# A change to a kernel

A Trainium2 kernel in raw Bass. Each change is traced through the code before it is run; then its result is given, and at the end why.

## The inputs

From the reference program:

~~~python
kernel_name = 'mk_perceiver_d2_seqx_r4_9baca3'
~~~

The reference program's inputs, by name, type and shape:

~~~text
x: float32 [1, 128, 256]
ctx_1024: float32 [1, 12544, 256]
mask_BxSxS2_bf1: bool [1, 128, 12544]
L0_xattn_Wq: float32 [256, 256]
L0_xattn_Wkv: float32 [256, 512]
L0_xattn_Wo: float32 [256, 256]
L0_attn_Wq: float32 [256, 768]
L0_attn_Wk: float32 [256, 768]
L0_attn_Wv: float32 [256, 1536]
L0_attn_Wg: float32 [256, 1536]
L0_attn_Wo: float32 [1536, 256]
L0_attn_conv_q: float32 [768, 4]
L0_attn_conv_k: float32 [768, 4]
L0_attn_conv_v: float32 [1536, 4]
L0_attn_Wgk: float32 [256, 12]
L0_attn_Wb: float32 [256, 12]
L0_attn_b_b: float32 [12]
L0_attn_A_log: float32 [12]
L0_attn_dt_bias: float32 [12]
L0_attn_g_norm_weight: float32 [128]
L0_ffn_router_w: float32 [8, 256]
L0_ffn_router_b: float32 [8]
L0_ffn_expert_w: float32 [8, 256, 256]
L0_ffn_expert_b: float32 [8, 256]
L1_xattn_Wq: float32 [256, 256]
L1_xattn_bq: float32 [256]
L1_xattn_Wk: float32 [256, 256]
L1_xattn_bk: float32 [256]
L1_xattn_Wv: float32 [256, 256]
L1_xattn_bv: float32 [256]
L1_attn_Wqkv: float32 [768, 256]
L1_attn_Wout: float32 [256, 256]
L1_attn_Wgate: float32 [256, 256]
L1_attn_bgate: float32 [256]
L1_attn_decay_param: float32 [16]
L1_ffn_Wg: float32 [256, 8]
L1_ffn_bg: float32 [8]
L1_ffn_We: float32 [8, 256, 256]
L1_ffn_be: float32 [8, 256]
~~~

## The kernel

This version passes the check below. Parts that the changes do not touch are left out, as marked.

~~~python
from contextlib import ExitStack
import concourse.bass as bass
from concourse import mybir
F32 = mybir.dt.float32
BF16 = mybir.dt.bfloat16
U8 = mybir.dt.uint8
ALU = mybir.AluOpType
ACT = mybir.ActivationFunctionType
AX = mybir.AxisListType
P = 128
D = 256
DC = D // P
M = 12544
CT = 7
# ... lines 15 to 35 left out
NH, DK, DV = 12, 64, 128
# ... lines 37 to 40 left out
GH = 4
NG = NH // GH
LEVELS = (1, 2, 4, 8, 16, 32, 64)
MASKS = 1 + 3 * (len(LEVELS) - 1) + 3
E = 8
HL, DL = 16, 16
def build(nc, a, out):
# ... lines 48 to 50 left out
    def S(name):
        if name not in sems:
            sems[name] = nc.alloc_semaphore(name)
        return sems[name]
# ... lines 55 to 66 left out
    def nth(name):
        counts[name] = counts.get(name, 0) + 1
        return counts[name]
    def bc(ap, axis, shape):
        return ap.unsqueeze(axis).to_broadcast(shape)
    def wcols(w, c=DC):
        return w.rearrange("(c p) n -> p c n", c=c)
    def sb(st, name, shape, dt=F32):
        return st.enter_context(nc.sbuf_tensor(name, shape, dt))
    def running_maximum(dve, x, c, s, mx, top, run, reads, steps):
        dve.wait_ge(S("smread" + x), reads * (c + 1))
        dve.tensor_reduce(top[:], mx[:], AX.X, ALU.max).then_inc(S("maxstep" + x), 1)
# ... lines 79 to 81 left out
    with ctx:
        psum = ctx.enter_context(nc.psum_tensor("bank", [P, 8, 512], F32))
        bank = [psum[:, i, :] for i in range(8)]
# ... lines 85 to 87 left out
        ident = sb(keep, "ident", [P, P])
        identb = sb(keep, "identb", [P, P], BF16)
        onesb = sb(keep, "onesb", [P, P], BF16)
        tri = sb(keep, "tri", [P, P])
        below = sb(keep, "below", [P, P])
        mhalf = sb(keep, "mhalf", [P, NH])
        level = sb(keep, "level", [P, len(LEVELS) - 1, P])
        half = sb(keep, "half", [P, 2])
# ... lines 96 to 100 left out
        def ln_dve(dve, tag):
# ... lines 102 to 106 left out
            dve.tensor_scalar(xn[:], xres[:], mv[:, 0:1], rstd[:, 0:1], ALU.subtract, ALU.mult).then_inc(S(tag + "_xn"), 1)
            dve.wait_ge(S(tag + "_xn"), nth(tag + "_xn"))
        def ln_pool(pool, tag):
            pool.wait_ge(S(tag + "_var"), 1)
            pool.tensor_scalar(rstd[:], mv[:, 1:2], LN_EPS, None, ALU.add).then_inc(S(tag + "_rstd"), 1)
# ... lines 112 to 114 left out
        def ln_pe(pe, tag, b):
            pe.wait_ge(S(tag + "_xn"), 1)
            for k in range(DC):
                ins = pe.transpose(bank[b][:, k * P:(k + 1) * P], xn[:, k * P:(k + 1) * P], ident[:])
            ins.then_inc(S(tag + "_xnT"), 1)
        def spin(pe, b, n):
            for _ in range(n):
                pe.matmul(bank[b][:, 0:P], ident[:], ident[:], start=True, stop=True)
# ... lines 123 to 129 left out
        SQ = 32
# ... lines 131 to 148 left out
        vpair = sb(gw, "vpair", [P, TAPS * 2 * GH * P])
# ... lines 150 to 213 left out
        NQ = P // SQ
        BYDVE = (0, 1, 2, 3, 5)
        PE0 = (
            "p0", "p1", "p2", "p3", "p4", "p5", "p6", "K0", "K1", "R", "K2", "K3", "S0", "S1", "S2", "S3", "J0", "V0",
            "S4", "S5", "S6", "S7", "J1", "V1", "V2", "J2", "V3", "V4", "J3", "V5", "V6")
        LAST0 = (
            "p0", "p1", "p2", "p3", "p4", "p5", "p6", "X0", "X1", "R", "X2", "P0", "P1", "P2", "X3", "X4", "P3", "X5", "X6", "P4", "P5", "P6")
        ACT0 = (
            "O", "K0", "K1", "K2", "K3", "J0", "V0", "J1", "V1", "V2", "E0", "J2", "V3", "E1", "V4", "E2", "J3", "E3", "V5", "V6", "F0")
        DVE0 = (
            ("T0", "T1", "T2", "T3", "Y") + tuple(f"A{i}" for i in range(6)) + ("Z", "S0", "S1", "S2", "S3", "A6", "A7", "S4", "S5", "S6", "S7", "M0") +
# ... lines 225 to 230 left out
        def load_quarters(eng, tile, m, name):
            rows = m.rearrange("(i t) d -> t i d", t=SQ)
            for j in range(P // SQ):
                eng.dma_start(tile[j * SQ:(j + 1) * SQ], rows[:, :, j * QC:(j + 1) * QC]).then_inc(S(name), 16)
# ... lines 235 to 246 left out
        def turn_context(dve, k, c, s, n):
# ... lines 248 to 258 left out
            groups = slice(half * HG, (half + 1) * HG)
# ... lines 260 to 263 left out
        def load_permuted(sp, tile, m, name):
            rows = input_rows(m)
            for j in range(P // SQ):
                sp.dma_start(tile[j * SQ:(j + 1) * SQ], rows[j]).then_inc(S(name), 16)
# ... lines 268 to 272 left out
        def first_gpsimd(pool):
            pool.memset(mhalf[:], -0.5).then_inc(S("mhalf"), 1)
            pool.wait_ge(S("mhalf"), 1)
            pool.memset(ident[:], 0.0).then_inc(S("ident"), 1)
            pool.wait_ge(S("ident"), nth("ident"))
            pool.affine_select(out=ident[:], in_=ident[:], compare_op=ALU.not_equal, fill=1.0, base=0,
                                          pattern=[[-1, P]], channel_multiplier=1).then_inc(S("ident"), 1)
            pool.wait_ge(S("ident"), nth("ident"))
# ... lines 281 to 297 left out
        def first_tensor(pe):
            pe.wait_ge(S("ident"), 2)
# ... lines 300 to 325 left out
        with nc.Block(no_gpsimd_drain=True) as block:
            @block.gpsimd
            def _(pool):
                first_gpsimd(pool)
                pool.tensor_copy(identb[:], ident[:]).then_inc(S("identb"), 1)
# ... lines 331 to 333 left out
                pool.memset(tri[:], 1.0).then_inc(S("tri"), 1)
                pool.wait_ge(S("tri"), nth("tri"))
                pool.affine_select(out=tri[:], in_=tri[:], compare_op=ALU.is_ge, fill=0.0, base=0,
                                              pattern=[[1, P]], channel_multiplier=-1).then_inc(S("tri"), 1)
                pool.wait_ge(S("tri"), nth("tri"))
                pool.memset(below[:], 1.0).then_inc(S("below"), 1)
                pool.wait_ge(S("below"), nth("below"))
                pool.affine_select(out=below[:], in_=below[:], compare_op=ALU.is_gt, fill=0.0, base=0,
                                              pattern=[[-1, P]], channel_multiplier=1).then_inc(S("below"), 1)
                pool.wait_ge(S("below"), nth("below"))
                pool.memset(level[:], 0.0).then_inc(S("masks"), 1)
                pool.wait_ge(S("masks"), nth("masks"))
                for n, z in enumerate(LEVELS[:-1]):
                    v = level[:, n].rearrange("p (b u) -> p b u", u=2 * z)
# ... lines 348 to 363 left out
                def parts(c, k):
# ... lines 365 to 372 left out
                    pool.tensor_tensor(kh[:, 1, b], f, kh[:, 0, b], ALU.subtract).then_inc(S("k21"), 1)
                    pool.wait_ge(S("k21"), 4 * c + k + 1)
                    pool.tensor_tensor(f, f, kh[:, 0, b], ALU.subtract).then_inc(S("kr1"), 1)
                    pool.wait_ge(S("kr1"), 4 * c + k + 1)
                    pool.tensor_tensor(kh[:, 2, b], f, kh[:, 1, b], ALU.subtract).then_inc(S("k31"), 1)
# ... lines 378 to 431 left out
            def _(pe):
# ... lines 433 to 437 left out
                def side(op, c, s, n):
# ... lines 439 to 449 left out
                    elif op[0] == "W":
                        pe.wait_ge(S("raw1_in"), 144)
                        for i in range(DC):
                            for o in range(DC):
                                ins = pe.transpose(bank[OB][:, (i * DC + o) * P:(i * DC + o + 1) * P],
                                                   raw1[:, 0, o, i * P:(i + 1) * P], ident[:])
# ... lines 456 to 467 left out
                    elif op[0] == "S":
# ... lines 469 to 474 left out
                        r = slice(h % 2 * D0, (h % 2 + 1) * D0)
# ... lines 476 to 488 left out
                def turn_exps(c, s, t):
# ... lines 490 to 493 left out
                    for h in range(H0):
                        ins = pe.transpose(bank[SX[t % 4]][:, h * P:(h + 1) * P], sc0[:, s, h, t * P:(t + 1) * P], ident[:])
# ... lines 496 to 515 left out
                def turn(c):
                    pe.wait_ge(S("ots0"), c + 1)
                    pe.wait_ge(S("acc0"), 4 * c + 1)
                    for j in range(H0 // 2):
                        ins = pe.transpose(bank[OB][:, j * P:(j + 1) * P], ots0[:, j * P:(j + 1) * P], ident[:])
# ... lines 521 to 523 left out
                def step(c, s, n, plan=PE0):
# ... lines 525 to 527 left out
                    for op in plan:
                        k = int(op[1:] or 0)
                        if op[0] == "X":
# ... lines 531 to 533 left out
                        elif op[0] in "pR":
                            if isinstance(c, int) and c == 0:
                                continue
                            if op[0] == "R":
# ... lines 538 to 545 left out
            def _(dve):
                first_vector(dve)
                def side(op, c, s, n):
# ... lines 549 to 551 left out
                    elif op[0] == "S":
# ... lines 553 to 561 left out
                        dve.tensor_tensor_reduce(out=sc0[:, s, h, half * HCH:(half + 1) * HCH],
                                                 in0=bank[SX[k % 4]][:, 0:HCH],
                                                 in1=pen0[:, half * HCH:(half + 1) * HCH], scale=1.0,
                                                 scalar=LOWEST, op0=ALU.add, op1=ALU.max,
# ... lines 566 to 575 left out
                    elif op[0] == "M":
# ... lines 577 to 582 left out
                        dve.tensor_tensor(dm0[:, s], run0[:, 1 - s], run0[:, s], ALU.subtract).then_inc(S("dm0"), 1)
                def rescale(c, s):
                    dve.wait_ge(S("acc0"), 4 * c + 1)
                    dve.wait_ge(S("f0"), c + 1)
                    dve.tensor_tensor(acc0[:], acc0[:], bc(f0[:, s, :], 2, [P, H0, D0 + 1]), ALU.mult).then_inc(S("acc0"), 1)
                    for half in range(2):
                        dve.wait_ge(S("acc0"), 4 * c + 2 + half)
                        dve.tensor_tensor(acc0[:, :, D0], acc0[:, :, D0], den0[:, s, :, half],
                                          ALU.add).then_inc(S("acc0"), 1)
                    dve.wait_ge(S("ob0"), c + 1)
                    dve.tensor_tensor(acc0[:, :, 0:D0], acc0[:, :, 0:D0],
                                      bank[OB][:, 0:D].rearrange("p (h d) -> p h d", h=H0),
                                      ALU.add).then_inc(S("acc0"), 1)
                def penalty(c, s, n):
# ... lines 597 to 599 left out
                    dve.tensor_scalar(pen0[:], mask0[:, s], MASKED, -MASKED, ALU.mult,
                                      ALU.add).then_inc(S("pen0"), 1)
                penalty(0, 0, 0)
                dve.wait_ge(S("run0_lowest"), 1)
                def turn_exps(c, s, op):
# ... lines 605 to 610 left out
                    rows = sc0[i * SQ:(i + 1) * SQ, s].rearrange("q h (t u m) -> q u h t m", t=CT, u=NQ)
                    dve.transpose(pT0[j * SQ:(j + 1) * SQ, :, :, i * SQ:(i + 1) * SQ].rearrange("m t h q -> m h t q"),
                                  rows[:, j]).then_inc(S("turn0"), 1)
# ... lines 614 to 620 left out
                def step(c, s, n):
                    first = isinstance(c, int) and c == 0
                    for op in DVE0:
                        if op[0] == "A":
                            turn_exps(c, s, op)
                        elif op == "Z":
                            if not first:
                                rescale(c - 1, 1 - s)
                        elif op == "Y":
# ... lines 630 to 641 left out
            def _(act):
# ... lines 643 to 686 left out
                def exps(c, s, half, h):
                    cols = slice(half * HCH, (half + 1) * HCH)
# ... lines 689 to 718 left out
                steps(act, step, last)
        l0.close()
        gd = ExitStack()
        xpad = sb(gd, "xpad", [P, 2 * KB, P + TAPS - 1])
        cv = sb(gd, "cv", [P, CB, P])
        vp = vpair[:].rearrange("p (k s b t) -> p k s b t", k=TAPS, s=2, b=GH)
        spare0 = sb(gd, "spare0", [P, 1])
        gz = sb(gd, "gz", [P, 2 * NH])
        ge = sb(gd, "ge", [P, 2 * NH])
        gp = sb(gd, "gp", [P, NH])
        beta = sb(gd, "beta", [P, NH])
        gk = sb(gd, "gk", [P, NH])
        nk = sb(gd, "nk", [P, NH])
        ck = sb(gd, "ck", [P, NH])
        rk = sb(gd, "rk", [P, NH])
        tq = sb(gd, "tq", [P, NH])
        ss = sb(gd, "ss", [P, NH])
        sg = sb(gd, "sg", [P, NH, DV])
# ... lines 737 to 747 stand in the diff
        at = sb(gd, "at", [P, NH, P])
        oh = R
        oT = Ek
        GROUPS = ((KB, 4), (KB + 4, 2), (0, 4), (4, 2), (2 * KB, 4), (2 * KB + 4, 4), (2 * KB + 8, 4))
        GBANK = (0, 1, 2, 3, 6, 5, 6)
        PARTS = (0, 0, 2, 3, 5, 7, 9)
        DB, ZB, XB, SIDE = (4, 5, 6), (7, 0, 1), (4, 2, 3), (5, 6, 5)
        KP = (0, 0, 3)
        EBANK = (5, 6, 5, 6, 4, 2, 3, 4)
        EFREED = {2: 1, 3: 2, 7: 5}
        NL = len(LEVELS) - 2
        HALF = P // 2
        def hb(g):
# ... lines 761 to 766 stand in the diff
        def even_odd(tile, g):
            return tile[:, hb(g)].rearrange("p (j e) t -> p e j t", e=2)
        spent = []
        STILL = ("rms", "og", "on", "oT_psum", "oT", "ew0_in", "e0T_psum", "e0T", "x2_psum", "x2", "vscr_mid", "moe0rw_in")
        with nc.Block(no_gpsimd_drain=True) as block:
            @block.sync
            def _(sp):
                sp.dma_start(ew[:], a["L0_ffn_expert_w"].rearrange("e (c p) d -> p (e c) d", p=P)).then_inc(S("ew0_in"), 16)
                sp.dma_start(rwmoe0[:], a["L0_ffn_router_w"]).then_inc(S("moe0rw_in"), 16)
                sp.wait_ge(S("v1mid"), CT)
                sp.dma_start(vscr[NCH - 2].rearrange("p t w -> p (t w)"),
                             v1s[:, 0].rearrange("p t w -> p (t w)")).then_inc(S("vscr_mid"), 16)
                sp.wait_ge(S("vscr_mid"), 16)
            @block.vector
            def _(dve):
                dve.tensor_scalar(fl0[:], run0[:, 1], -MASKED / 2, None, ALU.is_gt).then_inc(S("o0step"), 1)
                dve.wait_ge(S("o0step"), nth("o0step"))
                dve.tensor_tensor(rd0[:], acc0[:, :, D0], fl0[:], ALU.mult).then_inc(S("o0step"), 1)
# ... lines 785 to 790 left out
                dve.tensor_tensor(o3, acc0[:, :, 0:D0], bc(rd0[:], 2, [P, H0, D0]), ALU.mult).then_inc(S("o0"), 1)
                dve.wait_ge(S("o0"), nth("o0"))
                dve.wait_ge(S("x1_psum"), 1)
                dve.tensor_tensor(xres[:], xres[:], bank[6][:, 0:D], ALU.add).then_inc(S("x1"), 1)
# ... lines 795 to 797 left out
                dve.tensor_tensor(gz[:], bank[7][:, 0:2 * NH], gbias[:], ALU.add).then_inc(S("gstep"), 1)
# ... lines 799 to 808 left out
                dve.tensor_scalar(ge[:], ge[:], 1.0, None, ALU.add).then_inc(S("ge1"), 1)
# ... lines 810 to 813 left out
                dve.tensor_tensor(gp[:], gp[:], ge[:, 0:NH], ALU.add).then_inc(S("gstep"), 1)
# ... lines 815 to 818 left out
                dve.tensor_tensor(R[:], bc(tri[:], 1, [P, NH, P]), bc(gk[:], 2, [P, NH, P]), ALU.mult).then_inc(S("R"), 1)
                for g in range(2):
                    b0, n = GROUPS[g]
                    dve.wait_ge(S("tap"), g + 1)
                    for j in range(TAPS - 1):
                        for b in range(b0, b0 + n):
                            ins = dve.scalar_tensor_tensor(out=cv[:, b], in0=xpad[:, b, j:j + P],
                                                           scalar=convw[:, b, j:j + 1], in1=cv[:, b],
                                                           op0=ALU.mult, op1=ALU.add)
                        if j == TAPS - 2:
                            ins.then_inc(S("conv"), 1)
                        else:
                            ins.then_inc(S("convstep"), 1)
                            dve.wait_ge(S("convstep"), nth("convstep"))
                dve.wait_ge(S("silu"), 2)
                dve.tensor_tensor(sq[:, 0:KB], cv[:, KB:2 * KB], cv[:, KB:2 * KB], ALU.mult).then_inc(S("sq"), 1)
                dve.wait_ge(S("n2k"), 1)
                dve.tensor_scalar(nk[:], bank[ZB[0]][:, 0:NH], 1e-6, None, ALU.add).then_inc(S("nk"), 1)
                dve.wait_ge(S("nk"), 1)
                dve.reciprocal(ck[:], nk[:]).then_inc(S("ck"), 1)
                dve.wait_ge(S("ck"), 1)
                dve.tensor_tensor(ck[:], ck[:], beta[:], ALU.mult).then_inc(S("ck"), 1)
                for g in range(NG):
                    dve.wait_ge(S("Ec"), g + 1)
# ... lines 843 to 851 stand in the diff
                    dve.wait_ge(S("vT"), g + 1)
# ... lines 853 to 866 stand in the diff
                    if n == NL:
                        query_rows(2)
                    for g in range(NG):
                        dve.wait_ge(S("XZ"), NG * (n - 1) + g + 1)
# ... lines 871 to 882 stand in the diff
                for g in range(NG):
                    values_rows(g)
                for g in range(NG):
                    dve.wait_ge(S("dmm"), g + 1)
                    dve.wait_ge(S("w"), g + 1)
                    dve.tensor_tensor(w[HALF:, hb(g)], w[HALF:, hb(g)], b4(ZB[g])[HALF:], ALU.subtract).then_inc(S("dl"), 1)
                dve.wait_ge(S("sgw"), 1)
                dve.wait_ge(S("tq"), 1)
                def normalised(g):
                    dve.wait_ge(S("og"), g + 1)
                    dve.wait_ge(S("rms"), g + 1)
                    dve.tensor_tensor(oh[:, hb(g)], oh[:, hb(g)], bc(ss[:, hb(g)], 2, [P, GH, DV]), ALU.mult).then_inc(S("on"), 1)
                for g in range(NG):
                    dve.wait_ge(S("osq"), g + 1)
                    dve.tensor_reduce(ss[:, hb(g)], Z[:, hb(g)], AX.X, ALU.add).then_inc(S("ss"), 1)
                    dve.wait_ge(S("ss"), 2 * g + 1)
                    dve.tensor_tensor(ss[:, hb(g)], ss[:, hb(g)], tq[:, hb(g)], ALU.add).then_inc(S("ss"), 1)
                    dve.tensor_tensor(oh[:, hb(g)], b4(XB[g]), sg[:, hb(g)], ALU.mult).then_inc(S("og"), 1)
                    if g:
                        normalised(g - 1)
                normalised(NG - 1)
                dve.wait_ge(S("x2_psum"), 1)
                dve.tensor_tensor(xres[:], xres[:], bank[SIDE[0]][:, 0:D], ALU.add).then_inc(S("x2"), 1)
                dve.wait_ge(S("x2"), nth("x2"))
            @block.scalar
            def _(act):
                def tap(g):
                    b0, n = GROUPS[g]
                    act.wait_ge(S("cproj"), g + 1)
                    act.copy(xpad[:, b0:b0 + n, TAPS - 1:], b4(GBANK[g])[:, 0:n])
# ... lines 913 to 916 left out
                def keep_rows(g):
                    b0, n = GROUPS[g]
                    act.wait_ge(S("cproj"), g + 1)
                    act.copy(xpad[:, b0:b0 + n, TAPS - 1:], b4(GBANK[g])[:, 0:n]).then_inc(S("qcopy"), 1)
# ... lines 921 to 935 left out
                def gate(g):
                    act.wait_ge(S("gproj"), g + 1)
                    act.activation(sg[:, hb(g)], b4(SIDE[g]), ACT.Silu).then_inc(S("sg"), 1)
# ... lines 939 to 969 left out
                for g in range(NG):
                    act.wait_ge(S("dsum"), g + 1)
                    act.activation(Ek[:, hb(g)], b4(DB[g]), ACT.Exp).then_inc(S("Ek"), 1)
                act.wait_ge(S("ck"), 2)
                for g in range(NG):
                    act.wait_ge(S("Ek"), g + 1)
                    for h in range(g * GH, (g + 1) * GH):
                        ins = act.activation(Ec[:, h], Ek[:, h], ACT.Copy, scale=ck[:, h:h + 1])
                    ins.then_inc(S("Ec"), 1)
# ... lines 979 to 986 left out
                for n in range(1, NL):
# ... lines 988 to 1003 left out
                for g in range(NG):
                    act.wait_ge(S("wmm"), g + 1)
                    act.copy(w[:, hb(g)], b4(XB[g])).then_inc(S("w"), 1)
                for g in range(NG):
                    act.wait_ge(S("zmm"), g + 1)
                    act.copy(Z[HALF:, hb(g)], b4(ZB[g])[HALF:]).then_inc(S("z"), 1)
                for g in range(NG):
                    act.wait_ge(S("omm"), g + 1)
                    act.activation(Z[:, hb(g)], b4(XB[g]), ACT.Square).then_inc(S("osq"), 1)
                def expert(i):
                    act.wait_ge(S("e0T_psum"), i + 1)
                    act.copy(eT0[:, :, i, :], bank[EBANK[i]][:].rearrange("p (k o) -> p k o", k=DC)).then_inc(S("e0T"), 1)
                for i in range(4):
                    expert(i)
                for g in range(NG):
                    act.wait_ge(S("oT_psum"), g + 1)
                    act.copy(oT[:, hb(g)], b4(ZB[g])).then_inc(S("oT"), 1)
                    if g == 0:
                        expert(4)
                        expert(5)
            @block.tensor
            def _(pe):
                def heads(g, b, lhs, rhs, name, transpose=False):
                    for j in range(GH):
                        h = g * GH + j
                        o = bank[b][:, j * P:(j + 1) * P]
# ... lines 1030 to 1035 stand in the diff
                        b = b0 + j
                        for k in range(DC):
                            ins = pe.matmul(bank[GBANK[g]][:, j * P:(j + 1) * P], Wc[:, k, b * P:(b + 1) * P], hT[:, k, :],
                                            start=(k == 0), stop=(k == DC - 1))
                    ins.then_inc(S("cproj"), 1)
                def gate(g):
                    for k in range(DC):
                        ins = pe.matmul(bank[SIDE[g]][:], hT[:, k, :], Wg[:, k, g * 512:(g + 1) * 512],
                                        start=(k == 0), stop=(k == DC - 1))
                    ins.then_inc(S("gproj"), 1)
                def norms(b, b0, name):
                    for k in range(KB):
                        ins = pe.matmul(bank[b][:, 2 * k:2 * k + 2], sq[:, b0 + k], half[:], start=True, stop=True)
                    ins.then_inc(S(name), 1)
                def against_keys(g, b, other, name):
                    for h in range(g * GH, (g + 1) * GH):
                        e, o = h % 2, g % 2 * D + h % GH // 2 * P
                        ins = pe.matmul(bank[b + e][:, o:o + P], cv[e * DK:(e + 1) * DK, KB + h // 2],
                                        cv[e * DK:(e + 1) * DK, other + h // 2], start=True, stop=True)
                    ins.then_inc(S(name), 1)
                def into_rows(g):
                    pe.wait_ge(S("oT"), g + 1)
                    for h in range(g * GH, (g + 1) * GH):
                        ins = pe.matmul(bank[SIDE[0]][:, 0:D], oT[:, h], Wo[:, h], start=(h == 0), stop=(h == NH - 1))
                    if g == NG - 1:
# ... lines 1061 to 1074 left out
                for k in range(DC):
                    ins = pe.transpose(bank[7][:, k * P:(k + 1) * P], o0[:, k * P:(k + 1) * P], ident[:])
                ins.then_inc(S("o0T_psum"), 1)
                pe.wait_ge(S("o0T"), 1)
                pe.wait_ge(S("wo0_in"), 16)
                for k in range(DC):
                    ins = pe.matmul(bank[6][:, 0:D], oT0[:, k, :], Wo0[:, k, :], start=(k == 0), stop=(k == DC - 1))
                ins.then_inc(S("x1_psum"), 1)
                for t in range(1, 4):
                    mid_values(t)
                ln_pe(pe, "ln1", 7)
                spin(pe, 3, 2)
                pe.wait_ge(S("ln1_hT"), 1)
                pe.wait_ge(S("gw_in"), 16 * GW_LOADS)
                for k in range(DC):
                    ins = pe.matmul(bank[7][:, 0:2 * NH], hT[:, k, :], Wgb[:, k, :], start=(k == 0), stop=(k == DC - 1))
                ins.then_inc(S("gates_psum"), 1)
                for g in range(4):
                    project(g)
                for t in range(4, CT):
                    mid_values(t)
                pe.wait_ge(S("R"), 1)
# ... lines 1097 to 1103 stand in the diff
                spin(pe, 2, 5)
                pe.wait_ge(S("sq"), 1)
                norms(ZB[0], 0, "n2k")
                for g in range(NG):
                    if g == 2:
                        pe.wait_ge(S("Ek"), 1)
                    against_keys(g, KP[g], KB, "KK")
                for g in range(2):
                    pe.wait_ge(S("Ek"), g + 2)
                    gate(g)
                for n in range(1, NL + 1):
                    for g in range(NG):
                        if n == 1:
                            if g == 1:
                                pe.wait_ge(S("sg"), 1)
                                gate(2)
                            if g == 2:
                                pe.wait_ge(S("sg"), 2)
                                project(4)
# ... lines 1123 to 1129 stand in the diff
                        norms(SIDE[0], KB, "n2q")
                    if n == NL:
                        pe.wait_ge(S("at"), 2)
                        against_keys(2, SIDE[0], 0, "KQ")
                    for g in range(NG):
                        pe.wait_ge(S("Z"), NG * (n - 1) + g + 1)
# ... lines 1136 to 1144 stand in the diff
                    if n == 2:
                        pe.wait_ge(S("vp"), PARTS[4])
                        project(6)
                    if n == 4:
                        pe.wait_ge(S("tq"), 1)
                        pe.wait_ge(S("vp"), PARTS[6])
                        against_keys(0, SIDE[0], 0, "KQ")
                        against_keys(1, SIDE[0], 0, "KQ")
                for g in range(NG):
                    if g < 2:
                        pe.wait_ge(S("at"), 3)
                    else:
                        pe.wait_ge(S("vt"), 1)
                    pe.wait_ge(S("silu"), 5 + g)
                    heads(g, SIDE[g], lambda h: cv[:, 2 * KB + h], None, "vT", True)
# ... lines 1160 to 1166 stand in the diff
                        h = g * GH + j
                        ins = pe.matmul(bank[ZB[g]][HALF:, j * P:(j + 1) * P], AT[0:HALF, h, HALF:], w[0:HALF, h, :],
                                        start=True, stop=True)
                    ins.then_inc(S("zmm"), 1)
                for g in range(NG):
# ... lines 1172 to 1178 stand in the diff
                    pe.wait_ge(S("dl"), g + 1)
                    heads(g, XB[g], lambda h: at[:, h], lambda h: w[:, h], "omm")
                def expert(i):
                    if i in (2, 3):
                        pe.wait_ge(S("e0T"), EFREED[i])
                    if EBANK[i] in XB and i < 7:
                        pe.wait_ge(S("og"), XB.index(EBANK[i]) + 1)
                    for k in range(DC):
                        for c in range(DC):
                            ins = pe.transpose(bank[EBANK[i]][:, (k * DC + c) * P:(k * DC + c + 1) * P],
                                               ew[:, i * DC + c, k * P:(k + 1) * P], ident[:])
                    ins.then_inc(S("e0T_psum"), 1)
                pe.wait_ge(S("ew0_in"), 16)
                for i in range(4):
                    expert(i)
                for g in range(NG):
                    pe.wait_ge(S("on"), g + 1)
                    heads(g, ZB[g], lambda h: oh[:, h], None, "oT_psum", True)
                    if g == 0:
                        expert(4)
                        expert(5)
                    if g:
                        into_rows(g - 1)
                into_rows(NG - 1)
# ... lines 1203 to 1208 stand in the diff
                    pool.memset(vp[:, j, :, :, 0:TAPS - 1 - j].rearrange("p s b t -> p (s b) t"), 0.0).then_inc(S("vp_zero"), 1)
                def add_taps(g):
                    b0, n = GROUPS[g]
                    c, t = cv[:, b0:b0 + n], [vp[:, k, g % 2, 0:n] for k in range(TAPS)]
                    pool.wait_ge(S("vp"), PARTS[g])
                    pool.tensor_tensor(c, t[3], t[2], ALU.add).then_inc(S("tapsum"), 1)
                    pool.wait_ge(S("tapsum"), nth("tapsum"))
                    pool.tensor_tensor(c, c, t[1], ALU.add).then_inc(S("tapsum"), 1)
                    pool.wait_ge(S("tapsum"), nth("tapsum"))
                    pool.tensor_tensor(c, c, t[0], ALU.add).then_inc(S("convp"), 1)
                pool.wait_ge(S("U1"), NG)
                pool.wait_ge(S("nk"), 1)
                pool.tensor_tensor(rk[:], nk[:], mhalf[:], ALU.pow).then_inc(S("rk"), 1)
# ... lines 1222 to 1229 stand in the diff
                pool.wait_ge(S("gnw"), 1)
                pool.wait_ge(S("sg"), NG)
                pool.tensor_tensor(sg[:], sg[:], bc(gnw[:], 1, [P, NH, DV]), ALU.mult).then_inc(S("sgw"), 1)
                for g in range(NG):
                    pool.wait_ge(S("ss"), 2 * g + 2)
                    pool.tensor_tensor(ss[:, hb(g)], ss[:, hb(g)], mhalf[:, hb(g)], ALU.pow).then_inc(S("rms"), 1)
                spent.extend(name for name in sems if name not in STILL)
                clear(pool, spent)
        gd.close()
        xa.close()
        gw.close()
        def experts(tag, router, router_rows, router_bias, expert_bias, top, last, loads=None, clears=None, turned=None, x=xres, turn_last=None, rw=None):
            mo = ExitStack()
            eT = turned
            rwT = sb(mo, "rwT" + tag, [P, DC, E])
            rw = rw or sb(mo, "rw" + tag, [E, D])
            rb = sb(mo, "rb" + tag, [P, E])
            eb = sb(mo, "eb" + tag, [E, D])
# ... lines 1248 to 1292 left out
            def mixture_tensor(pe):
                if last:
                    pe.wait_ge(S(n("eT")), 5)
                if router_rows:
                    pe.wait_ge(S(n("rw_in")), 16)
                    for k in range(DC):
                        ins = pe.transpose(bank[1][:, k * E:(k + 1) * E], rw[:, k * P:(k + 1) * P], ident[0:E, 0:E])
# ... lines 1300 to 1319 left out
                pe.transpose(bank[1][0:E, 0:P], wt[:], ident[:]).then_inc(S(n("wtT_psum")), 1)
# ... lines 1321 to 1336 left out
            def mixture_vector(dve):
# ... lines 1338 to 1341 left out
                dve.tensor_scalar(xn[:], x[:], mv[:, 0:1], None, ALU.subtract).then_inc(S(n("ln_xn")), 1)
# ... lines 1343 to 1347 left out
                dve.scalar_tensor_tensor(out=lg[:], in0=bank[2][:, 0:E], scalar=rstd[:, 0:1], in1=rb[:], op0=ALU.mult,
                                         op1=ALU.add).then_inc(S(n("step")), 1)
                dve.wait_ge(S(n("step")), nth(n("step")))
                dve.tensor_reduce(best[:], lg[:], AX.X, ALU.max).then_inc(S(n("step")), 1)
                dve.wait_ge(S(n("step")), nth(n("step")))
                dve.tensor_scalar(lx[:], lg[:], best[:, 0:1], None, ALU.subtract).then_inc(S(n("shifted")), 1)
                dve.wait_ge(S(n("shifted")), nth(n("shifted")))
                dve.wait_ge(S(n("order")), E)
                for r in range(top):
                    if r:
                        dve.scalar_tensor_tensor(out=lg[:], in0=pick[:], scalar=LOWEST, in1=lg[:], op0=ALU.mult,
                                                     op1=ALU.add).then_inc(S(n("step")), 1)
                        dve.wait_ge(S(n("step")), nth(n("step")))
                        dve.tensor_reduce(best[:], lg[:], AX.X, ALU.max).then_inc(S(n("step")), 1)
# ... lines 1362 to 1366 left out
                    dve.tensor_reduce(best[:], eq[:], AX.X, ALU.max).then_inc(S(n("step")), 1)
# ... lines 1368 to 1370 left out
                    if r:
                        dve.tensor_tensor(chosen[:], chosen[:], pick[:], ALU.add).then_inc(S(n("step")), 1)
# ... lines 1373 to 1379 left out
                dve.tensor_reduce(total[:], ex[:] if top == 1 else wt[:], AX.X, ALU.add).then_inc(S(n("step")), 1)
# ... lines 1381 to 1389 left out
                for e in range(E):
                    if e == E - 1:
                        dve.wait_ge(S(n("bias_psum")), 1)
                        dve.tensor_tensor(xres[:], xres[:], bank[2][:, 0:D], ALU.add).then_inc(S(n("step")), 1)
                        dve.wait_ge(S(n("step")), nth(n("step")))
                    dve.wait_ge(S(n("y")), e // 2 + 1 + e // (E - 1))
                    dve.scalar_tensor_tensor(out=xres[:], in0=y_psum(e),
                                                 scalar=wr[:, e:e + 1], in1=xres[:], op0=ALU.mult, op1=ALU.add
# ... lines 1398 to 1408 left out
        ots1 = home[:, OAT:OAT + GH * P]
        o1 = home[:, OAT + GH * P:OAT + GH * P + D]
        blk16 = home[:, OAT + GH * P + D:OAT + GH * P + D + P]
        qf = home[:, OAT + GH * P + D + P:OAT + GH * P + 2 * D + P].rearrange("p (b q) -> p b q", b=DC)
        q3 = home[:, OAT + GH * P + 2 * D + P:OAT + GH * P + 2 * D + P + 3 * DC * P // 2].bitcast(BF16).rearrange(
# ... lines 1414 to 1432 left out
        p1 = sb(l1, "p1", [P, PR, GH * P])
# ... lines 1434 to 1436 left out
        GPARTS = 4
        def gather(sp, c, half):
            for part in range(GPARTS):
                heads = slice(part * H1 // GPARTS, (part + 1) * H1 // GPARTS)
                sp.dma_start(krows[half][0:KROWS, c % R1, heads].rearrange("r h m -> r (h m)"),
                             kscr[half][c].rearrange("j (d h) b m -> (j d) (h b) m", d=D1)[:, heads].rearrange("r h m -> r (h m)")
                             ).then_inc(S(f"krows{half}_{c % R1}"), 16)
        def fetch_values(sp, c):
            for tiles in (slice(0, HT[0]), slice(HT[0], CT)):
# ... lines 1446 to 1479 left out
        def turn_last_tensor(pe):
            for i in (6, 7):
                for k in range(DC):
                    for c in range(DC):
                        ins = pe.transpose(bank[EBANK[i]][:, (k * DC + c) * P:(k * DC + c + 1) * P],
                                           ew[:, i * DC + c, k * P:(k + 1) * P], ident[:])
# ... lines 1486 to 1495 left out
        UNITS = CT * H1 // GH
        SLOTS = 3
        SPLIT = 7
        PLAN1 = (
            (("S7",), ("S8",), ("R",)),
# ... lines 1501 to 1506 left out
        LAST1 = (
            (("S7",), ("S8", "S9"), ("R",)),
# ... lines 1509 to 1514 left out
        def plan1(c, t, k):
            for op in (LAST1 if c == NCH - 2 else PLAN1)[t][k]:
                if op == "R":
                    if c > 0:
                        yield "R", c - 1, 0
# ... lines 1520 to 1528 left out
        SMSEQ = PRO1 + tuple(op for c in range(NCH) for t in range(CT) for k in range(SLOTS) for op in plan1(c, t, k)) + (("R", NCH - 1, 0),)
# ... lines 1530 to 1534 left out
        def second_sync(sp):
            def rows(c):
                sp.wait_ge(S("n3T1"), c + 1)
                for k in range(3):
                    sp.dma_start(qrows[KROWS + k:KROWS + k + 1, c % 2],
                                 n3T1[k * HP:k * HP + H1, c % 2, :]).then_inc(S(f"mrow1_{c % 2}"), 16)
# ... lines 1541 to 1552 left out
            rows(0)
# ... lines 1554 to 1559 left out
            for c in range(NCH):
# ... lines 1561 to 1565 left out
                if c + 1 < NCH:
                    rows(c + 1)
# ... lines 1568 to 1579 left out
        def second_gpsimd(pool):
            def maximum(c):
# ... lines 1582 to 1588 left out
                pool.tensor_tensor(neg1[:], neg1[:], n31[:, 0, 0:H1], ALU.subtract).then_inc(S("maxstep1"), 1)
# ... lines 1590 to 1592 left out
                pool.tensor_tensor(n31[:, 2, 0:H1], neg1[:], n31[:, 1, 0:H1], ALU.subtract).then_inc(S("n31"), 1)
                if some(c - 1):
                    pool.wait_ge(S("f1"), c - 1)
                pool.tensor_tensor(dm1[:, s], run1[:, 1 - s], run1[:, s], ALU.subtract).then_inc(S("dm1"), 1)
            def rescale(c):
                pool.wait_ge(S("acc1"), 2 * c + 1)
                pool.wait_ge(S("f1"), c + 1)
                pool.tensor_tensor(acc1[:], acc1[:], bc(f1[:, c % 2, :], 2, [P, H1, D1 + 1]), ALU.mult).then_inc(S("acc1"), 1)
# ... lines 1601 to 1619 left out
            ones_rows(0, slice(0, 1))
            ones_rows(1, slice(0, 1))
            ones_rows(0, slice(1, R1))
            for c in range(NCH):
# ... lines 1624 to 1626 left out
                else:
                    pool.wait_ge(S("dm1"), 1)
                    ones_rows(1, slice(1, R1))
                    block_mask()
            rescale(NCH - 1)
        def second_tensor(pe):
# ... lines 1633 to 1657 left out
            def turn(c):
                pe.wait_ge(S("ots1"), c + 1)
                sm_free(("R", c, 0))
                b = sm_bank(("R", c, 0))
                for j in range(4):
                    ins = pe.transpose(bank[b][:, j * P:(j + 1) * P], ots1[:, j * P:(j + 1) * P], ident[:])
# ... lines 1664 to 1671 left out
            def scores(c, u):
# ... lines 1673 to 1683 left out
                cols = slice((t - half * HT[0]) * P, (t - half * HT[0] + 1) * P)
                for i in range(GH):
                    h = GH * j + i
# ... lines 1687 to 1689 left out
            def values(c, u):
# ... lines 1691 to 1696 left out
                for i in range(GH):
                    h = GH * j + i
# ... lines 1699 to 1713 left out
            for i, b in enumerate(LB):
                for k in range(DC):
                    for c in range(2):
                        ins = pe.transpose(bank[b][:, (k * 2 + c) * P:(k * 2 + c + 1) * P],
                                           lraw[:, 2 * i + c, k * P:(k + 1) * P], ident[:])
# ... lines 1719 to 1773 left out
        def second_vector(dve):
            def query():
                dve.wait_ge(S("q1_psum"), 1)
                for b in range(DC):
                    dve.tensor_scalar(qf[:, b], bank[5][:, b * P:(b + 1) * P], b1[:, 0, b:b + 1], S1,
                                                ALU.add, ALU.mult).then_inc(S("qf"), 1)
# ... lines 1780 to 1782 left out
                dve.tensor_tensor(qf[:], qf[:], q3[:, 0], ALU.subtract).then_inc(S("qf"), 1)
# ... lines 1784 to 1786 left out
                dve.tensor_tensor(q3[:, 2], qf[:], q3[:, 1], ALU.subtract).then_inc(S("q3"), 1)
                dve.wait_ge(S("q3"), nth("q3"))
            def largest(c, h):
                b = sm_bank(("S", c, h))
                dve.wait_ge(S("sm1"), H1 * c + h + 1)
                dve.tensor_reduce(mx1[:, c % 2, h:h + 1],
                                  psum[:, b:b + 2, :].rearrange("p b n -> p (b n)")[:, 0:CH],
                                  AX.X, ALU.max).then_inc(S("smread1"), 1)
# ... lines 1795 to 1805 left out
            def add_values(c):
                dve.wait_ge(S("acc1"), 2 * c + 2)
                dve.wait_ge(S("ob1"), c + 1)
                dve.tensor_tensor(acc1[:], acc1[:],
                                  bank[sm_bank(("R", c, 0))].rearrange("p (h d) -> p h d", h=H1)[:, :, 0:D1 + 1],
                                  ALU.add).then_inc(S("acc1"), 1)
            def side(kind, c, h):
# ... lines 1813 to 1816 left out
                elif kind == "R":
# ... lines 1818 to 1820 left out
            dve.tensor_tensor(xres[:], xres[:], bv1[:], ALU.add).then_inc(S("x3"), 1)
# ... lines 1822 to 1901 left out
        def linear_vector(dve):
# ... lines 1903 to 1906 left out
            dve.tensor_tensor(o3, acc1[:, :, 0:D1], bc(rd1[:], 2, [P, H1, D1]), ALU.mult).then_inc(S("lstep"), 1)
            dve.wait_ge(S("lstep"), nth("lstep"))
            dve.tensor_tensor(xres[:], xres[:], o1[:], ALU.add).then_inc(S("lstep"), 1)
# ... lines 1910 to 1912 left out
            dve.tensor_scalar(dec[:], dec[:], 1.0, None, ALU.add).then_inc(S("decstep"), 1)
# ... lines 1914 to 1925 left out
            dve.scalar_tensor_tensor(out=k, in0=two_blocks(3), scalar=0.0, in1=ek, op0=ALU.max, op1=ALU.add).then_inc(S("phi"), 1)
            dve.wait_ge(S("phi"), 1)
            for c in range(DC):
                d = dec[:, c:c + 1].to_broadcast([P, P])
                dve.tensor_tensor_scan(scan[:, 2 + c], d, k[:, c], 0.0, ALU.mult, ALU.add).then_inc(S("kscan"), 1)
            dve.wait_ge(S("exps"), 2)
            dve.scalar_tensor_tensor(out=q, in0=two_blocks(4), scalar=0.0, in1=eq, op0=ALU.max, op1=ALU.add).then_inc(S("phi"), 1)
# ... lines 1933 to 1942 left out
            for c in range(DC):
                d = dec[:, c:c + 1].to_broadcast([P, P])
                dve.tensor_tensor_scan(scan[:, c], d, kvp[:, c], 0.0, ALU.mult, ALU.add).then_inc(S("vscan"), 1)
# ... lines 1946 to 1951 left out
            dve.tensor_tensor(kvp[:], ol[:], v, ALU.subtract).then_inc(S("mixstep"), 1)
# ... lines 1953 to 1956 left out
        def linear_scalar(act):
# ... lines 1958 to 1969 left out
            act.copy(rden[:].rearrange("p (h d) -> p h d", h=HL), bc(den[:], 2, [P, HL, DL])).then_inc(S("rden_wide"), 1)
# ... lines 1971 to 1979 left out
        def linear_tensor(pe):
            def wout(k):
                return lT[:, k, 6:8, :].rearrange("p c o -> p (c o)")
            def expert(i):
                if i >= 4:
                    pe.wait_ge(S("moe1eT"), i - 3)
                for k in range(DC):
                    for c in range(DC):
                        ins = pe.transpose(bank[EB[i % 4]][:, (k * DC + c) * P:(k * DC + c + 1) * P],
                                           ew[:, i * DC + c, k * P:(k + 1) * P], ident[:])
# ... lines 1990 to 2010 left out
            pe.matmul(bank[4][:, 0:D], ident[:], xres[:], start=True, stop=False)
# ... lines 2012 to 2014 left out
            for c in range(DC):
                ins = pe.transpose(bank[3][:, c * P:(c + 1) * P], rden[:, c * P:(c + 1) * P], ident[:])
# ... lines 2017 to 2087 left out
~~~

## The check

Each version is built for the chip and then run in the instruction-level simulator with its race detector on. The run must end, and the outputs must be finite and agree with the reference within bounds. A version can fail by a data race, a semaphore race, a deadlock, NaN or inf, wrong values, a read of memory that it has not written, or a refusal by the build. The simulator fills memory that was never written with NaN and refuses most reads of bytes that still belong to an earlier tile.

## Change 1, to the kernel above

~~~diff
--- before.py
+++ after.py
@@ -737,11 +737,13 @@
         R = sb(gd, "R", [P, NH, P])
         Ek = sb(gd, "Ek", [P, NH, P])
         Ec = sb(gd, "Ec", [P, NH, P])
-        DT = sb(gd, "DT", [P, NH, P])
+        hidden = sb(gd, "hidden", [P, P])
+        levelc = sb(gd, "levelc", [P, len(LEVELS), P // 2])
         sq = sb(gd, "sq", [P, CB // 2, P])
         AT = sb(gd, "AT", [P, NH, P])
-        X = sb(gd, "X", [P, NH, P])
-        U = sb(gd, "U", [P, NH, P])
+        X = sb(gd, "X", [P, NH, P // 2])
+        U = sb(gd, "U", [P, NH, P // 2])
+        Y = sb(gd, "Y", [P, NH, P // 2])
         Z = sb(gd, "Z", [P, NH, P])
         vt = sb(gd, "vt", [P, NH, DV])
         w = sq
@@ -761,6 +763,10 @@
             return slice(g * GH, (g + 1) * GH)
         def b4(i):
             return bank[i][:].rearrange("p (h t) -> p h t", h=GH)
+        def b4c(i):
+            return bank[i][:, 0:GH * HALF].rearrange("p (h t) -> p h t", h=GH)
+        def rows(half):
+            return slice(half * HALF, (half + 1) * HALF)
         def two(i, g):
             return psum[:, i:i + 2, g % 2 * D:(g % 2 + 1) * D].rearrange("p e (j t) -> p e j t", t=P)
         MIDBANK = ((5, 0), (4, 0), (4, D), (5, 0), (7, 0), (7, D), (6, 0))
@@ -843,9 +849,13 @@
                     dve.wait_ge(S("KK"), max(g + 1, 2))
                     dve.tensor_tensor(even_odd(AT, g), two(KP[g], g), even_odd(Ec, g), ALU.mult).then_inc(S("AT"), 1)
                     dve.wait_ge(S("AT"), g + 1)
-                    dve.tensor_tensor(U[:, hb(g)], AT[:, hb(g)], bc(level[:, 0], 1, [P, GH, P]), ALU.mult).then_inc(S("Ustep"), 1)
-                    dve.wait_ge(S("Ustep"), g + 1)
-                    dve.tensor_tensor(U[:, hb(g)], U[:, hb(g)], bc(ident[:], 1, [P, GH, P]), ALU.add).then_inc(S("U1"), 1)
+                    dve.wait_ge(S("levelc"), 4)
+                    for half in range(2):
+                        r = rows(half)
+                        dve.tensor_tensor(U[r, hb(g)], AT[r, hb(g), r], bc(levelc[r, 0], 1, [HALF, GH, HALF]), ALU.mult
+                                          ).then_inc(S("Ustep"), 1)
+                    dve.wait_ge(S("Ustep"), 2 * g + 2)
+                    dve.tensor_tensor(U[:, hb(g)], U[:, hb(g)], bc(levelc[:, NL + 1], 1, [P, GH, HALF]), ALU.add).then_inc(S("U1"), 1)
                     dve.wait_ge(S("U1"), g + 1)
                     dve.transpose(X[:, hb(g)], U[:, hb(g)]).then_inc(S("X1"), 1)
                 def values_rows(g):
@@ -853,14 +863,14 @@
                     dve.tensor_tensor(vt[:, hb(g)], b4(SIDE[g]), bc(rk[:, hb(g)], 2, [P, GH, P]), ALU.mult).then_inc(S("vt"), 1)
                 def query_rows(g):
                     dve.wait_ge(S("KQ"), max(g + 1, 2))
-                    dve.tensor_tensor(even_odd(at, g), two(SIDE[0], g), even_odd(DT, g), ALU.mult).then_inc(S("at"), 1)
+                    dve.tensor_tensor(even_odd(at, g), two(SIDE[0], g), even_odd(Ec, g), ALU.mult).then_inc(S("at"), 1)
                 for n in range(1, NL + 1):
                     for g in range(NG):
                         if n > 1:
                             dve.wait_ge(S("X"), NG * (n - 2) + g + 1)
                             dve.transpose(U[:, hb(g)], X[:, hb(g)]).then_inc(S("U"), 1)
                         dve.wait_ge(S("Zmm"), NG * (n - 1) + g + 1)
-                        dve.tensor_tensor(Z[:, hb(g)], b4(ZB[g]), bc(level[:, n], 1, [P, GH, P]), ALU.mult).then_inc(S("Z"), 1)
+                        dve.tensor_tensor(Y[:, hb(g)], b4c(ZB[g]), bc(levelc[:, n], 1, [P, GH, HALF]), ALU.mult).then_inc(S("Z"), 1)
                     if n == 4:
                         dve.wait_ge(S("n2q"), 1)
                         dve.tensor_scalar(tq[:], bank[SIDE[0]][:, 0:NH], 1e-6, DV * LN_EPS * DK, ALU.add, ALU.mult).then_inc(S("tq"), 1)
@@ -871,12 +881,11 @@
                         if n < NL:
                             if n == 1:
                                 dve.wait_ge(S("X1"), g + 1)
-                            dve.tensor_tensor(X[:, hb(g)], X[:, hb(g)], b4(XB[g]), ALU.subtract).then_inc(S("X"), 1)
+                            dve.tensor_tensor(X[:, hb(g)], X[:, hb(g)], b4c(XB[g]), ALU.subtract).then_inc(S("X"), 1)
                         else:
                             dve.wait_ge(S("U"), NG * (NL - 2) + g + 1)
-                            dve.tensor_tensor(U[:, hb(g)], U[:, hb(g)], b4(XB[g]), ALU.subtract).then_inc(S("U5"), 1)
+                            dve.tensor_tensor(U[:, hb(g)], U[:, hb(g)], b4c(XB[g]), ALU.subtract).then_inc(S("U5"), 1)
                     if n == 4:
-                        dve.wait_ge(S("DT"), 1)
                         query_rows(0)
                         query_rows(1)
                 dve.wait_ge(S("rk"), 2)
@@ -1030,6 +1039,12 @@
                         ins = pe.transpose(o, lhs(h), ident[:]) if transpose else \
                             pe.matmul(o, lhs(h), rhs(h), start=True, stop=True)
                     ins.then_inc(S(name), 1)
+                def blocks(g, b, lhs, rhs, name, width):
+                    for j in range(GH):
+                        for half in range(2):
+                            r, h = rows(half), g * GH + j
+                            ins = pe.matmul(bank[b][r, j * width:(j + 1) * width], lhs(r, h), rhs(r, h), start=True, stop=True)
+                    ins.then_inc(S(name), 1)
                 def project(g):
                     b0, n = GROUPS[g]
                     for j in range(n):
@@ -1097,7 +1112,10 @@
                 for g in range(NG):
                     if g == 2:
                         pe.wait_ge(S("v1mid"), CT)
-                    pe.matmul(bank[DB[g]][:], below[:], R[:, hb(g)].rearrange("p h t -> p (h t)"), start=True,
+                    if g == 0:
+                        pe.wait_ge(S("hidden"), 1)
+                    pe.matmul(b4(DB[g]), ident[:], bc(hidden[:], 1, [P, GH, P]), start=True, stop=False)
+                    pe.matmul(bank[DB[g]][:], below[:], R[:, hb(g)].rearrange("p h t -> p (h t)"), start=False,
                               stop=True).then_inc(S("dsum"), 1)
                 pe.wait_ge(S("masks"), MASKS)
                 pe.wait_ge(S("qcopy"), 2)
@@ -1123,7 +1141,7 @@
                             pe.wait_ge(S("X1"), g + 1)
                         else:
                             pe.wait_ge(S("X"), NG * (n - 2) + g + 1)
-                        heads(g, ZB[g], lambda h: AT[:, h], lambda h: X[:, h], "Zmm")
+                        blocks(g, ZB[g], lambda r, h: AT[r, h, r], lambda r, h: X[r, h], "Zmm", HALF)
                     if n == 4:
                         pe.wait_ge(S("sqq"), 1)
                         pe.wait_ge(S("vp"), PARTS[5])
@@ -1136,9 +1154,9 @@
                         if n > 1:
                             pe.wait_ge(S("U"), NG * (n - 2) + g + 1)
                         if n < NL:
-                            heads(g, XB[g], lambda h: U[:, h], lambda h: Z[:, h], "XZ")
+                            blocks(g, XB[g], lambda r, h: U[r, h], lambda r, h: Y[r, h], "XZ", HALF)
                         else:
-                            heads(g, XB[g], lambda h: Z[:, h], lambda h: U[:, h], "XZ")
+                            blocks(g, XB[g], lambda r, h: Y[r, h], lambda r, h: U[r, h], "XZ", HALF)
                     if n == 1:
                         pe.wait_ge(S("sg"), 3)
                         project(5)
@@ -1160,7 +1178,7 @@
                 for g in range(NG):
                     pe.wait_ge(S("U5"), g + 1)
                     pe.wait_ge(S("vt"), g + 1)
-                    heads(g, XB[g], lambda h: U[:, h], lambda h: vt[:, h], "wmm")
+                    blocks(g, XB[g], lambda r, h: U[r, h], lambda r, h: vt[r, h], "wmm", P)
                 for g in range(NG):
                     pe.wait_ge(S("w"), g + 1)
                     for j in range(GH):
@@ -1172,7 +1190,7 @@
                     pe.wait_ge(S("z"), g + 1)
                     for j in range(GH):
                         h = g * GH + j
-                        ins = pe.matmul(bank[ZB[g]][HALF:, j * P:(j + 1) * P], U[HALF:, h, HALF:], Z[HALF:, h, :],
+                        ins = pe.matmul(bank[ZB[g]][HALF:, j * P:(j + 1) * P], U[HALF:, h], Z[HALF:, h, :],
                                         start=True, stop=True)
                     ins.then_inc(S("dmm"), 1)
                 for g in range(NG):
@@ -1203,6 +1221,14 @@
             @block.gpsimd
             def _(pool):
                 pool.memset(xpad[:, :, 0:TAPS - 1], 0.0).then_inc(S("xpad_zero"), 1)
+                pool.tensor_scalar(hidden[:], tri[:], -1.0, 1e4, ALU.add, ALU.mult).then_inc(S("hidden"), 1)
+                pool.wait_ge(S("hidden"), 1)
+                for half in range(2):
+                    r = rows(half)
+                    pool.tensor_copy(levelc[r, 0:NL + 1], level[r, :, r]).then_inc(S("levelc"), 1)
+                    pool.wait_ge(S("levelc"), nth("levelc"))
+                    pool.tensor_copy(levelc[r, NL + 1], ident[r, r]).then_inc(S("levelc"), 1)
+                    pool.wait_ge(S("levelc"), nth("levelc"))
                 ln_pool(pool, "ln1")
                 pool.wait_ge(S("vscr_mid"), 16)
                 for j in range(TAPS - 1):
@@ -1222,8 +1248,6 @@
                 pool.wait_ge(S("rk"), 1)
                 pool.tensor_tensor(rk[:], rk[:], nk[:], ALU.mult).then_inc(S("rk"), 1)
                 add_taps(2)
-                pool.wait_ge(S("Ec"), NG)
-                pool.tensor_tensor(DT[:], Ec[:], bc(tri[:], 1, [P, NH, P]), ALU.mult).then_inc(S("DT"), 1)
                 for g in range(3, 7):
                     add_taps(g)
                 pool.tensor_scalar(gnw[:], gnw[:], float(DV) ** 0.5, None, ALU.mult).then_inc(S("gnw"), 1)
~~~

### Trace

1. Hunks in order.
 - Buffers: `DT` goes; `hidden` [128,128] and `levelc` [128,7,64] arrive; `X` and `U` shrink to 64 columns per head; `Y` is new at that size; `Z` stays.
 - Helpers `b4c` (first 256 columns of a bank as four 64s) and `rows(half)`.
 - DVE: `U` is built per half from `AT[r, hb(g), r]`, with `Ustep` at two per group; `query_rows` reads `Ec`; the level product goes to `Y`; `X` and `U` subtract `b4c(XB[g])`; the wait on `DT` goes.
 - PE: `blocks`; a mask matmul into banks 4, 5, 6; `Zmm`, `XZ`, `wmm` by halves; `dmm` reads `U[HALF:, h]`.
 - Pool: makes `hidden` and `levelc`; the `DT` product and its wait on `Ec` go.

2. Space, per partition: `DT` gives back 6144 B, and `X`, `U` give back 3072 B each. `hidden` takes 512, `levelc` 7*64*4 = 1792, `Y` 3072. The net is 6912 B less, so no limit is approached.

3. Is the mask right? `tri[p,t]` is 1 where t >= p, from `pattern=[[1, P]], channel_multiplier=-1`, `is_ge`. So `hidden` = (tri-1)*1e4 is 0 for t >= p and -1e4 below. The matmul `ident` by `bc(hidden[:], 1, [P, GH, P])` puts that row for row into each head's 128 columns of the bank. `below.T @ R` then adds with `start=False`. At t < p that second sum is empty, since its index must exceed p and not exceed t. The total is -1e4 and `ACT.Exp` gives 0. At t >= p zero is added to the old sum. `Ec = Ek * ck` therefore equals the old `DT = Ec * tri`, which is what `query_rows` wants.

4. Does the accumulation hold? The `start=True` matmul covers all 512 columns and 128 partitions of its bank, setting the written-bits. The second adds over the same bytes. The PSUM page of the Trainium skill has matmul writes landing in issue order, with the first clearing the bits. `dsum` is raised by the second only, so ACT sees the finished sum. For g=2 the wait on `v1mid` stands ahead of both matmuls, and for g=0 the `hidden` wait is added to those already in place. The bank is taken at the same point in PE order as before.

5. Does `AT` lose something it needs? Old `AT` was full, new `AT` has t < s zeroed. Its readers are level 0 (a part of `AT` that adds into `U`), `Zmm` (transposed, then level-masked), and `zmm` with `AT[0:HALF, h, HALF:]`. In the last, s < 64 <= t, wholly kept. In `Zmm` the product `A @ X` at a masked place has row in the later half-block and column in the earlier one, so only entries with t > s enter. The form of `level` is in left-out lines; the algorithm `X - X Z` with `U` as the transpose needs level 0 above the diagonal and the later ones below it in the product. That reading fits.

6. Does the 64-wide layout lose entries? Levels 0 to 5 stand for z = 1 to 32, blocks up to 64, so all off-diagonal 64-blocks of `U` and `X` were zero. `levelc[r, 0:NL + 1]` is six entries, equal to `level`'s six; entry 6 takes `ident[r, r]`. All seven are written on both halves before `levelc` reaches 4, through waits 1, 2, 3, 4 by `nth`. DVE waits for 4 ahead of the first read.

7. DVE transposes: the DVE page says 32x32 blocks are turned independently. `X1` turns 2x2 blocks at level 0. At n=2, X has blocks of 4; at n=5, after z=16, blocks of 32. All lie in a diagonal 32-block, in place within the 64 columns. The z=32 step at n=5 is applied to `U` itself by `Y.T @ U`, and no turn follows. Good.

8. Loop counts. `Ustep`: g=0 ends at 2, wait 2; g=1 wait 4; g=2 wait 6. The two halves write disjoint partitions. For n=1, g=0: `Zmm` waits `X1` >= 1 and writes columns j*64 on partitions 0-63 and 64-127; `b4c(ZB[0])` reads exactly those 256 columns, all written. `XZ` waits `Z` >= 1 and reads `Y`. At n=3, g=1 `Y` is rewritten after `Zmm` >= 8; PE issued that after `X` >= 5, raised after the reading `XZ` >= 5. At n=5 the subtraction into `U` waits `XZ` >= 13 and `U` >= 10. No unordered rewrite is left.

9. Operand rules. `blocks` uses K=64, M=64 at starts (0,0) and (64,64). The tile position follows the start partitions, and 64 is allowed. `wmm` uses N=128, four heads filling 512 columns. The DVE half products start `AT` and `levelc` both at partition 64 (or 0), so no quadrant mismatch arises.

10. Can two row tiles collide in one bank? The PSUM page quotes AWS that different row tiles may not access one bank at once, yet the measured collision is per bank and quadrant. Half 0 writes quadrants 0-1, half 1 quadrants 2-3. By the measured rule these are apart, and `start=True` in one half clears only its own quadrants. The strict AWS wording stays as a residual doubt.

11. Names. `half` is also a tensor that `norms` reads. Inside PE the loop variable lives in the nested `blocks`, so `norms` still sees the tensor. In the DVE and Pool functions the local `half` shadows it, but no printed line there reads the tensor. `rows` becomes a build-level function; later `rows` are local definitions.

12. Pool neighbours. `hidden` reads `tri`, whose last select was waited for in the first block. `level` comes from the first block's mask loop, whose final waits are left out; each printed mask step waits, and the copies' cores own the same partitions. These copies stand ahead of `ln_pool` and wait for nothing outside Pool, so no cycle forms.

13. Removed waits. Pool's `Ec` wait followed `U1` >= NG, which already comes after every `Ec`. The DVE wait on `DT` protected only `DT`; DVE itself waited on `Ec` for each g. `Z` now has ACT as first writer at `zmm` and PE reads only `Z[HALF:]` after `z`. `dmm` on `U[HALF:, h]` is the second 64-block, as before. The final `clear` follows `ss`, downstream of every wait on `hidden` and `levelc`.

14. Weighing: no certain fault was found. The riskiest new access is the pair of diagonal 64x64 matmuls into one bank, closed by `bank[b][r, j*width:(j+1)*width]` keeping the halves in different quadrants. Next is Pool's read of `level`, resting partly on left-out waits. The forecast is a pass.

Verdict before the run: it passes the check (chance of passing: 85 in 100).

### Result

The version passed the check. It also gave the right result on a Trainium2 chip.

## Why change 1 passed

A near version failed with a data race:

~~~text
RaceCondition: Serialization hazard (Pool instruction with Q7 core 4 reading SBUF partitions 64-79 then Pool instruction with Q7 core 0 reading SBUF partitions 64-79): the earlier instruction is Pool instruction #270 and engine Pool is only synchronized with Pool instructions through #268 when the current instruction issues; two Q7 cores both reading, or both writing, the same 16 SBUF partitions at the same time can corrupt data and hang the Pool engine (seen on trn2 hardware). Make the Pool engine wait for the earlier instruction's completion before it issues the current one.
Earlier instruction:
[cut]
~~~

From that version to this one:

~~~diff
--- before.py
+++ after.py
@@ -1222,9 +1222,12 @@
             def _(pool):
                 pool.memset(xpad[:, :, 0:TAPS - 1], 0.0).then_inc(S("xpad_zero"), 1)
-                pool.tensor_scalar(hidden[:], tri[:], -1.0, 1e5, ALU.add, ALU.mult).then_inc(S("hidden"), 1)
+                pool.tensor_scalar(hidden[:], tri[:], -1.0, 1e4, ALU.add, ALU.mult).then_inc(S("hidden"), 1)
+                pool.wait_ge(S("hidden"), 1)
                 for half in range(2):
                     r = rows(half)
                     pool.tensor_copy(levelc[r, 0:NL + 1], level[r, :, r]).then_inc(S("levelc"), 1)
+                    pool.wait_ge(S("levelc"), nth("levelc"))
                     pool.tensor_copy(levelc[r, NL + 1], ident[r, r]).then_inc(S("levelc"), 1)
+                    pool.wait_ge(S("levelc"), nth("levelc"))
                 ln_pool(pool, "ln1")
                 pool.wait_ge(S("vscr_mid"), 16)
~~~

The easiest place to break is the run of Pool instructions that changes start partition. `hidden[:]` from `tri[:]` starts at partition 0, so core 4 reads partitions 64-79. The `levelc` copies for `half` = 1 start at partition 64; cores are counted from the operand's start, so core 0 reads 64-79. The deciding rule comes from the message: two cores reading the same 16 partitions need a completion wait between the instructions. The GPSIMD page adds that consecutive Pool instructions are no barrier.

`pool.wait_ge(S("hidden"), 1)` supplies that wait. The near version lacked it and the waits on `levelc`. Its #270 is likely the `hidden` instruction and the later one a `half` = 1 copy: core 4 needs a start-0 operand reaching past partition 63, which the `half` = 0 copies are not. The change from `1e5` to `1e4` has no part in the message.

Waiting on `hidden` also covers the `xpad` memset, since each core takes instructions in order. The last `levelc` wait (value 4) separates the `half` = 1 copies from `ln_pool`'s full-height instruction. Dropping only one of these waits is not run.

The trace in hindsight. The forecast was right, but the trace passed over the place where the near version failed; no step closes it. Step 12 is false: "the copies' cores own the same partitions". Only the `half` = 0 copies keep the full-height map. For `half` = 1, core 0 takes partitions 64-79, which core 4 takes in a start-0 instruction. Step 6 lists waits 1, 2, 3, 4 but only as cover for the DVE read. Step 14 ranks the PE halves as riskiest.

Recounted and sound: 6912 B freed, `Zmm` 8, `X` 5, `XZ` 13, `U` 10.

Step 10's doubt over two row tiles in one bank did not show in the chip run, which was correct. Steps 5 and 12 rested on left-out mask lines.

To carry over. When a change adds Pool instructions whose operands start at another partition than their neighbours', count the Q7 cores from each operand's start and check for a completion wait before every change of start, even where both only read.
